# A change to a kernel

A Trainium2 kernel in raw Bass. Each change is traced through the code before it is run; then its result is given, and at the end why.

## The inputs

From the reference program:

~~~python
kernel_name = 'mk_lm_tower_d2_tok_ids512_r4_a0b03f'
~~~

The reference program's inputs, by name, type and shape:

~~~text
x: int32 [4, 512]
itok_BS_0_4999: int32 [4, 512]
fside_BS_numeric_value: float32 [4, 512]
mask_BS_i1_0: int32 [4, 512]
L0_tok_event_table: float32 [5000, 128]
L0_tok_value_table: float32 [1250, 128]
L0_tok_w1: float32 [1, 64]
L0_tok_b1: float32 [64]
L0_tok_w2: float32 [64, 128]
L0_tok_b2: float32 [128]
L0_attn_Wq: float32 [128, 128]
L0_attn_bq: float32 [128]
L0_attn_Wk: float32 [128, 128]
L0_attn_bk: float32 [128]
L0_attn_Wv: float32 [128, 128]
L0_attn_bv: float32 [128]
L0_attn_Wo: float32 [128, 128]
L0_attn_bo: float32 [128]
L0_ffn_Wq: float32 [128, 1024]
L0_ffn_bq: float32 [1024]
L0_ffn_keys: float32 [8, 2, 64, 64]
L0_ffn_w_down: float32 [4096, 128]
L0_ffn_w_up: float32 [4096, 128]
L1_attn_w_q: float32 [128, 512]
L1_attn_w_k: float32 [128, 512]
L1_attn_w_v: float32 [128, 512]
L1_attn_w_out: float32 [512, 128]
L1_attn_b_out: float32 [128]
L1_ffn_gate_weight: float32 [128, 16]
L1_ffn_w1: float32 [16, 128, 128]
L1_ffn_b1: float32 [16, 128]
L1_ffn_w2: float32 [16, 128, 128]
L1_ffn_b2: float32 [16, 128]
~~~

## The kernel

This version passes the check below. Parts that the changes do not touch are left out, as marked.

~~~python
import concourse.bass as bass
from concourse import mybir
from contextlib import ExitStack
# ... lines 4 to 11 stand in the diff
    B, S, D = 4, 512, 128
    TPB = S // P
    NT = B * TPB
    EPS = 1e-5
    HD = tok_w1.shape[0]
    H = 8
# ... lines 18 to 22 left out
    NK, TOP = 64, 8
    HK = H * TOP
    NU, NV = 128, 32
# ... lines 26 to 31 stand in the diff
    EMB = (0, 4, 5, 6)
    VD, VP = GP - 1, GP + 1
    LOGITS = (0, 1, 6)
    GATED = 9
    with ExitStack() as ctx:
        def sb(name, shape, dt=F32):
            return ctx.enter_context(nc.sbuf_tensor(name, shape, dt))
        def sem(name):
            return ctx.enter_context(nc.semaphore(name))
        bank = [ctx.enter_context(nc.psum_tensor(f"bank{i}", [P, 512], F32))[:, :] for i in range(2)]
# ... lines 42 to 47 stand in the diff
        mhalf = sb("mhalf", [P, TPB * H])
        phalf = sb("phalf", [P, TPB * H])
        def h_tile(t):
            return h[:, ds(t * D, D)]
        stats = sb("stats", [P, TPB, 6])
        mv = sb("mv", [P, TPB, 2])
        veps = sb("veps", [P, TPB])
        rstd = sb("rstd", [P, TPB])
        xn = sb("xn", [P, TPB, D])
        xnT = sb("xnT", [P, S])
# ... lines 58 to 67 left out
        wd_t = sb("wd", [P, NV * P])
        wu_t = sb("wu", [P, NV * D])
        wd = wd_t[:].rearrange("p (v u) -> p v u", v=NV)
# ... lines 71 to 74 left out
            def sb(self, name, shape, dt=F32):
                return self.stack.enter_context(nc.sbuf_tensor(name, shape, dt))
# ... lines 77 to 92 left out
        idx_v = sb("idx_v", [P, NT], I32)
        mask_i = sb("mask_i", [P, NT], I32)
        mask_f = sb("mask_f", [P, NT])
# ... lines 96 to 107 left out
        q4 = qkv0[:, :, 0:D].rearrange("p j (h d) -> p j h d", h=H)
        k4 = qkv0[:, :, D:2 * D].rearrange("p j (h d) -> p j h d", h=H)
        qa = q_aug[:].rearrange("p (j h) a -> p j h a", j=TPB)
# ... lines 111 to 157 stand in the diff
        wo1 = sD.sb("wo1", [P, H, D])
        wq1 = wd_t[:, 0:1024]
# ... lines 160 to 171 left out
        rmax = sE.sb("rmax", [P, 2, NT])
# ... lines 173 to 180 left out
        consts, v_zero = sem("consts_ready"), sem("v0_cleared")
# ... lines 182 to 186 left out
        class LN:
            def __init__(self, n):
                self.var = sem(n + "_var_ready")
                self.rstd = sem(n + "_rstd_ready")
                self.xn = sem(n + "_xn_ready")
                self.ps = sem(n + "_xnT_in_psum")
                self.sb = sem(n + "_xnT_in_sbuf")
        lnB, lnC, lnD, lnE = LN("lnB"), LN("lnC"), LN("lnD"), LN("lnE")
        class ATT:
            def __init__(self, n, mem, oT, group, scale):
                self.mem, self.oT, self.group, self.scale = mem, oT, group, scale
# ... lines 198 to 209 left out
                self.add = sem(n + "_h_added")
        a0, a1 = ATT("a0", mB, oT0, HPG, 1.0), ATT("a1", mD, oT1, 1, DH1 ** -0.5)
        qkv_ps, qkv_sb = sem("qkv_in_psum"), sem("qkv_in_sbuf")
        squares, dev_rdy, k_aug_rdy = sem("squares"), sem("q_centred"), sem("k_aug_ready")
        sig2, sigma, nf, enf, aug = sem("q_var"), sem("q_sigma"), sem("q_nf"), sem("q_exp_nf"), sem("aug_ready")
# ... lines 215 to 228 stand in the diff
        hid_ps, hid_sb, y_ps, y_add, b2_ps = sem("hid_in_psum"), sem("hid_ready"), sem("y_in_psum"), sem("y_added"), sem("b2_in_psum")
        seq_done = sem("sequence_done")
# ... lines 231 to 233 left out
        def _(sp):
# ... lines 235 to 253 left out
            sp.wait_ge(a0.add, B)
            sp.dma_start(vals_t[:, 0:1024], pk_wqT).then_inc(ld_pk, 16)
            sp.dma_start(vals_t[:, 1024:2048], pk_keys).then_inc(ld_pk, 16)
            sp.wait_ge(relu_rdy, NT * NV // IG)
# ... lines 258 to 260 left out
            sp.wait_ge(ffn_add, NT)
# ... lines 262 to 270 left out
        def _(pool):
# ... lines 272 to 276 left out
            nc.gpsimd.affine_select(out=ident[:], in_=ident[:], compare_op=ALU.not_equal, fill=1.0, base=0,
                                    pattern=[[-1, P]], channel_multiplier=1).then_inc(consts, 1)
            def gather(b):
                for t in range(b * TPB, (b + 1) * TPB):
                    for rows, idx, table in ((ev_rows, idx_e, event_table), (vv_rows, idx_v, value_table)):
                        nc.gpsimd.indirect_dma_start(
                            out=rows[:, t * D:(t + 1) * D], out_offset=None, in_=table,
                            in_offset=bass.IndirectOffsetOnAxis(ap=idx[:, t:t + 1].bitcast(U32), axis=0)).then_inc(gath[b], 16)
# ... lines 285 to 287 left out
            def rstd_step(ln, i, n):
                pool.wait_ge(ln.var, i + 1)
                nc.gpsimd.tensor_tensor(rstd[:, 0:n], veps[:, 0:n], mhalf[:, 0:n], ALU.pow).then_inc(ln.rstd, 1)
            def normalise(a, b):
                m = a.mem
                for s in range(UNITS):
# ... lines 294 to 296 left out
                    nc.gpsimd.tensor_tensor(m.en[:, s % 3, :], m.e[:, s % 3, :],
                                            m.rrec[:, s % 4:s % 4 + 1].to_broadcast([P, S]),
                                            ALU.mult).then_inc(a.nr, 1)
            def powers0(b):
                rstd_step(lnB, b, TPB)
                if isinstance(b, int) and b == 0:
# ... lines 303 to 308 left out
            with pool.Fori(0, B - 1) as b:
                normalise(a0, b)
# ... lines 311 to 359 stand in the diff
                rstd_step(lnD, b + 1, TPB)
            normalise(a1, B - 1)
            with pool.Fori(0, B) as b:
                rstd_step(lnE, b, TPB)
        @block.scalar
        def _(act):
            def copy_xnT(ln, i, n=S, src=None, dst=None):
                act.wait_ge(ln.ps, i + 1)
                nc.scalar.copy(xnT[:, 0:n] if dst is None else dst,
                               bank[7][:, 0:n]).then_inc(ln.sb, 1)
            def attention(a, b, next_ln=None):
# ... lines 371 to 385 left out
                def outT(g):
                    act.wait_ge(a.pv, b * UNITS + TPB * a.group * (g + 1))
                    nc.scalar.copy(a.oT[:, g, :], bank[4 + g % 2]).then_inc(a.ots, 1)
# ... lines 389 to 399 left out
            for b in range(B):
                nc.scalar.activation(tanhT[0:HD, b * S:(b + 1) * S], num_b[:, b * S:(b + 1) * S], ACT.Tanh,
                                     bias=b1c[:, 0:1], scale=w1c[:, 0:1]).then_inc(tanh_done, 1)
            def heads0(b):
# ... lines 404 to 411 left out
                nc.scalar.copy(k_st[:, :, :, 0, :].bitcast(F32R), k_aug[:].unsqueeze(2).to_broadcast([P, TPB * H, 2, AUG])).then_inc(st_hi, 1)
# ... lines 413 to 417 left out
                for n in range(H):
                    act.wait_ge(augT_ps, b * 2 * H + n + 1)
                    nc.scalar.copy(mB.kT[:, 0, n, :], bank[n % 4][:, :]).then_inc(augT_act, 1)
                    if n == 3:
                        act.wait_ge(nf, b + 1)
                        nc.scalar.activation(st0[:, 6], st0[:, 5], ACT.Exp, scale=-1.0).then_inc(enf, 1)
                act.wait_ge(aug, b + 1)
                nc.scalar.copy(q_st[:, :, 0:2, :].bitcast(F32R), q_aug[:].unsqueeze(2).to_broadcast([P, TPB * H, 2, AUG])).then_inc(st_hi, 1)
                for n in range(0, H, 2):
                    act.wait_ge(augT_ps, b * 2 * H + H + n + 1)
                    nc.scalar.copy(mB.qT[:, n, :], bank[n % 4][:, :]).then_inc(augT_act, 1)
            copy_xnT(lnB, 0)
            heads0(0)
            with act.Fori(0, B - 1) as b:
                attention(a0, b, lnB)
                heads0(b + 1)
            attention(a0, B - 1)
# ... lines 435 to 486 stand in the diff
                    if c >= 2:
                        act.wait_ge(vals_pool, t * VP + c)
# ... lines 489 to 519 stand in the diff
                    src = bank[n % 4][:, :]
                    if n < H:
                        nc.scalar.mul(mD.qT[:, n, :], src, a1.scale).then_inc(p1_hi, 1)
                    elif n < 2 * H:
                        nc.scalar.copy(mD.kT[:, 0, n - H, :], src).then_inc(p1_hi, 1)
                    else:
                        nc.scalar.copy(mD.v[:, n - 2 * H, :, 0:DH1],
                                       src.rearrange("p (h d) -> p h d", h=H)).then_inc(p1_hi, 1)
            copy_xnT(lnD, 0)
            heads1(0)
            with act.Fori(0, B - 1) as b:
# ... lines 531 to 533 left out
            for b in range(B):
                act.wait_ge(lnE.ps, b + 1)
                nc.scalar.copy(xnT[:], bank[7][:, :])
                nc.scalar.copy(xnT_all[:, b * S:(b + 1) * S], bank[7][:, :]).then_inc(lnE.sb, 1)
# ... lines 538 to 547 left out
            def keep_y0(e):
                act.wait_ge(y_ps, e + 1)
                nc.scalar.copy(y0[:, e, :], bank[2 + e % 2]).then_inc(y0_sb, 1)
            gelu(0, 0)
            act.wait_ge(affT_ps, 1)
            nc.scalar.copy(affT, bank[7][:, :]).then_inc(affT_sb, 1)
            for e in range(1, NE):
                gelu(0, e)
                keep_y0(e - 1)
                if e == GATED + 1:
                    act.wait_ge(gN_ps, 1)
                    nc.scalar.copy(gN, bank[6][:, :]).then_inc(gN_rdy, 1)
# ... lines 560 to 564 left out
        def _(dve):
            V = nc.vector
            def ln_stats(ln, first, n):
                for j in range(n):
                    V.bn_stats(stats[:, j, :], h_tile(first + j))
                dve.drain()
                for j in range(n):
                    V.bn_aggr(mv[:, j, :], stats[:, j, :])
                dve.drain()
                V.tensor_scalar(veps[:, 0:n], mv[:, 0:n, 1], EPS, None, ALU.add).then_inc(ln.var, 1)
            def ln_scale(ln, i, first, n):
                if ln is lnE and i:
                    dve.wait_ge(ln.ps, i)
                dve.wait_ge(ln.rstd, i + 1)
                for j in range(n):
                    last = V.tensor_scalar(xn[:, j, :], h_tile(first + j), mv[:, j, 0:1], rstd[:, j:j + 1],
                                           ALU.subtract, ALU.mult)
                last.then_inc(ln.xn, 1)
            def layer_norm(ln, i, first, n):
                ln_stats(ln, first, n)
                ln_scale(ln, i, first, n)
            def attention(a, b, next_ln=None):
# ... lines 587 to 596 left out
                def expT_lo(s):
                    hd, j = s // TPB, s % TPB
                    dve.wait_ge(a.hi, b * UNITS + s + 1)
                    part = m.eT[:, hd % 2, :, :, j * P:(j + 1) * P]
# ... lines 601 to 625 left out
            def embed(b):
                span = slice(b * S, (b + 1) * S)
# ... lines 628 to 636 left out
            def heads0(b, before=None):
# ... lines 638 to 680 left out
                V.tensor_tensor(st0[:, 5], st0[:, 3], st0[:, 4], ALU.mult).then_inc(nf, 1)
# ... lines 682 to 690 left out
                V.tensor_tensor(qa[:, :, :, 0:DH0], q4, wide(10), ALU.mult)
# ... lines 692 to 694 left out
                V.tensor_tensor(q_st[:, :, 2:4, :].bitcast(F32R), q_aug[:].unsqueeze(2).to_broadcast([P, TPB * H, 2, AUG]),
                                q_st[:, :, 0:2, :], ALU.subtract).then_inc(st_lo, 1)
# ... lines 697 to 700 left out
            layer_norm(lnB, 0, 0, TPB)
            heads0(0)
            with dve.Fori(0, B - 1) as b:
                attention(a0, b, lnB)
                heads0(b + 1, b)
            attention(a0, B - 1)
            residual(a0, B - 1)
# ... lines 708 to 723 stand in the diff
                dve.drain()
                V.tensor_tensor(pe_[:], b8[:], b8[:, :, 0:1].to_broadcast([P, H, TOP]),
                                ALU.subtract).then_inc(best, 1)
# ... lines 727 to 841 stand in the diff
                for n in range(2 * H + TPB):
                    if n == 2 * H and before is not None:
                        residual(a1, before)
                    dve.wait_ge(p1_hi, b * (2 * H + TPB) + n + 1)
                    src = bank[n % 4][:, :]
                    if n < H:
                        half = mD.qT[DH1:P, n, :]
                        V.scalar_tensor_tensor(half, src[DH1:P, :], a1.scale, half.bitcast(F32),
                                               ALU.mult, ALU.subtract).then_inc(p1_lo, 1)
                    elif n < 2 * H:
                        V.tensor_tensor(mD.kT[:, 1, n - H, :], src, mD.kT[:, 0, n - H, :].bitcast(F32),
                                        ALU.subtract).then_inc(p1_lo, 1)
                    else:
                        part = mD.v[:, n - 2 * H, :, :]
                        V.tensor_tensor(part[:, :, DH1:P], src.rearrange("p (h d) -> p h d", h=H),
                                        part[:, :, 0:DH1].bitcast(F32), ALU.subtract).then_inc(p1_lo, 1)
            layer_norm(lnD, 0, 0, TPB)
# ... lines 859 to 874 left out
            V.tensor_tensor(l3, l3, rmax[:, 0].unsqueeze(2).to_broadcast([P, NT, NE]),
                            ALU.subtract).then_inc(lg_exp_in, 1)
# ... lines 877 to 881 left out
            V.tensor_tensor(aff.rearrange("p j b e -> p (j b) e")[:, :, 0:NE], l3,
                            rmax[:, 1].unsqueeze(2).to_broadcast([P, NT, NE]), ALU.mult).then_inc(aff_rdy, 1)
            dve.wait_ge(affT_sb, 1)
            for r in range(CAP // 8):
                src = work if r else affT
# ... lines 887 to 928 left out
        def _(pe):
            mm, tp = nc.tensor.matmul, nc.tensor.transpose
            def transpose_xn(ln, i, n=TPB):
                pe.wait_ge(ln.xn, i + 1)
                for j in range(n):
                    last = tp(bank[7][:, j * P:(j + 1) * P], xn[:, j, :], ident[:])
                last.then_inc(ln.ps, 1)
# ... lines 936 to 967 left out
            def project(a, b, wo, bo):
                pe.wait_ge(a.ots, b * a.groups + a.groups)
                for j in range(TPB):
                    dst = bank[6][:, j * D:(j + 1) * D]
# ... lines 972 to 990 left out
            def heads0(b, before=None):
                pe.wait_ge(lnB.sb, b + 1)
                for j in range(TPB):
                    mm(bank[j][:, 0:3 * D], xnT[:, j * P:(j + 1) * P], wqkv0[:], start=True, stop=True).then_inc(qkv_ps, 1)
# ... lines 995 to 997 left out
                for n in range(2 * H):
# ... lines 999 to 1005 left out
                    for j in range(TPB):
                        row = j * H + n % H
                        src = q_st[:, row, :, :].rearrange("p q a -> p (q a)") if n >= H else \
# ... lines 1009 to 1016 left out
            with pe.Fori(0, B - 1) as b:
# ... lines 1018 to 1021 left out
            pe.wait_ge(bq_b, 1)
            pe.wait_ge(ld_pk, 48)
            for k, lhs in enumerate((wqT_s, bqb_s)):
                for q in range(2):
                    for n in range(H // 2):
                        hd = q * (H // 2) + n
                        last = mm(bank[2 * k + q][:, n * P:(n + 1) * P], lhs[:, hd, :], keys_s[:, hd, :],
                                  start=True, stop=True)
# ... lines 1030 to 1109 stand in the diff
                for part in range(2):
                    last = mm(bank[LOGITS[s % 3]][:, :], mD.qT[:, hd, j * P:(j + 1) * P], mD.kT[:, part, hd, :],
                              start=(part == 0), stop=(part == 1))
# ... lines 1113 to 1116 left out
            def heads1(b, before=None):
                pe.wait_ge(lnD.sb, b + 1)
                for n in range(2 * H + TPB):
                    if n == 2 * H and before is not None:
# ... lines 1121 to 1123 left out
                    if n < 2 * H:
                        w = (wq1, wk1)[n // H][:, (n % H) * P:(n % H + 1) * P]
                        last = mm(bank[n % 4][:, :], w, xnT[:], start=True, stop=True)
# ... lines 1127 to 1192 left out
def kernel(**inputs):
# ... lines 1194 to 1197 left out
    P, H, NK = 128, 8, 64
# ... lines 1199 to 1246 left out
~~~

## The check

Each version is built for the chip and then run in the instruction-level simulator with its race detector on. The run must end, and the outputs must be finite and agree with the reference within bounds. A version can fail by a data race, a semaphore race, a deadlock, NaN or inf, wrong values, a read of memory that it has not written, or a refusal by the build. The simulator fills memory that was never written with NaN and refuses most reads of bytes that still belong to an earlier tile.

## Change 1, to the kernel above

~~~diff
--- before.py
+++ after.py
@@ -4,8 +4,8 @@
 def tower(nc, x_idx, val_idx, num_rows, mask_idx, event_table, value_table, tok_w1, tok_b1, tok_w2b2,
           a0_wqkv, a0_bqkv, a0_wo, a0_bo, pk_wqT, pk_bq, pk_keys, pk_down, pk_up,
           a1_wq, a1_wk, a1_wv, a1_wo, a1_bo, moe_gate, moe_w1, moe_b1, moe_w2, moe_b2, out):
-    F32, BF16, F32R = mybir.dt.float32, mybir.dt.bfloat16, mybir.dt.float32r
-    I32, U32 = mybir.dt.int32, mybir.dt.uint32
+    F32, F16, F32R = mybir.dt.float32, mybir.dt.float16, mybir.dt.float32r
+    I32, U32, U16 = mybir.dt.int32, mybir.dt.uint32, mybir.dt.uint16
     ALU, ACT, AX = mybir.AluOpType, mybir.ActivationFunctionType, mybir.AxisListType
     ds = bass.ds
     P = 128
@@ -26,6 +26,9 @@
     HALF = P // 2
     GT = 16
     GP = HALF // GT
+    T2 = HALF // 2
+    P_UNIT = 1024.0
+    NG = NV // 4
     IG = 4
     NE, CAP = 16, S // 16 * 2
     EP = 32
@@ -42,6 +45,7 @@
         quad = ctx.enter_context(nc.psum_tensor("quad", [P, 4, 512], F32))
         bank += [quad[:, i, :] for i in range(4)]
         bank += [ctx.enter_context(nc.psum_tensor(f"bank{i}", [P, 512], F32))[:, :] for i in (6, 7)]
+        uvpT16 = bank[7].bitcast(F16)[:, 256:256 + 4 * P].rearrange("p (n t) -> p n t", n=4)
         h = sb("h", [P, NT * D])
         ident = sb("ident", [P, P])
         ones = sb("ones", [P, P])
@@ -111,47 +115,47 @@
         ka = k_aug[:].rearrange("p (j h) a -> p j h a", j=TPB)
         sB.close()
         sC = Scope()
-        relu_in = sC.sb("relu_in", [P, NV, P])
+        relu_in_t = sC.sb("relu_in", [P, 2, NV, P])
         vals_t = sC.sb("vals", [P, NV * P])
         vals = vals_t[:].rearrange("p (v t) -> p v t", v=NV)
-        one_u_t = sC.sb("one_u", [P, NU, HALF], BF16)
-        iota_u_t = sC.sb("iota_u", [P, NU, HALF], BF16)
-        one_u, iota_u = one_u_t[:], iota_u_t[:]
-        one_v = sC.sb("one_v", [P, NV, HALF], BF16)
-        w_v = sC.sb("w_v", [P, 3, 2, NV, HALF], BF16)
-        iota8 = sC.sb("iota8", [P, 1, TOP])
+        one_u = sC.sb("one_u", [P, T2, NU, 2], F16)
+        one_v = sC.sb("one_v", [P, T2, NV, 2], F16)
+        w_v = sC.sb("w_v", [P, T2, 2, 2, NV, 2], F16)
+        iota_u = sC.sb("iota_u", [P, NU, 2], F16)
+        iota8 = sC.sb("iota8", [P, TOP, HK], F16)
+        ident16 = sC.sb("ident16", [P, P], F16)
         wqT_s = vals_t[:, 0:1024].rearrange("p (h d) -> p h d", h=H)
         keys_s = vals_t[:, 1024:2048].rearrange("p (h n) -> p h n", h=H)
         bqb_s = vals_t[:, 2048:3072].rearrange("p (h t) -> p h t", h=H)
         keyw = sC.sb("keyw", [P, H * P])
-        keyb = sC.sb("keyb", [1, 2, H * P], F32R)
-        ones_r = sC.sb("ones_r", [1, P], F32R)
-        sc = sC.sb("sc", [P, H, 2, NK])
+        keyb = sC.sb("keyb", [P, H * P], F32R)
+        ones_r = sC.sb("ones_r", [P, P], F32R)
+        sc = sC.sb("sc", [P, 2, H, 2, NK])
         m8 = sC.sb("m8", [P, H, 2, TOP])
         i8 = sC.sb("i8", [P, H, 2, TOP], U32)
-        i8f = sC.sb("i8f", [P, H, TOP])
+        i8e = sC.sb("i8e", [P, 2, TOP, H, TOP], F16)
         g_sb = sC.sb("g_sb", [P, 3, GT * NV])
         pair_s = sC.sb("pair_s", [P, H, TOP, TOP])
         b8 = sC.sb("b8", [P, H, TOP])
-        bi = sC.sb("bi", [P, H, TOP], U32)
-        bab = sC.sb("bab", [P, 2, HK], U32)
-        ext = sC.sb("ext", [P, 2, HK, TOP])
-        ij = sC.sb("ij", [P, 2, HK])
-        jhi = sC.sb("jhi", [P, HK])
-        uvp = sC.sb("uvp", [P, 3, 2, HK])
+        bi = sC.sb("bi", [P, H, TOP], U16)
+        bab = sC.sb("bab", [P, 2, HK], U16)
+        ext = sC.sb("ext", [P, 2, TOP, HK], F16)
+        ij = sC.sb("ij", [P, 2, HK], F16)
+        jhi = sC.sb("jhi", [P, HK], F16)
+        uvp = sC.sb("uvp", [P, 4, 2, HK], F16)
+        p32 = sC.sb("p32", [P, HK])
         pe_ = sC.sb("pe_", [P, H, TOP])
         pz = sC.sb("pz", [P, 2, H])
-        uT = sC.sb("uT", [P, HALF], BF16)
-        vT = sC.sb("vT", [P, HALF], BF16)
-        pT = sC.sb("pT", [P, HALF])
-        pres = sC.sb("pres", [P, 2, HALF])
-        psp = sC.sb("psp", [P, 3, HALF], BF16)
+        uv = sC.sb("uv", [P, 2, 2, HALF], F16)
+        psp = sC.sb("psp", [P, 2, T2, 2, 2, 2], F16)
         sC.close()
-        def weigh_args(c, k, bank_copy):
+        def weigh_args(t, c, k, weights):
             tok = slice(c * GT + k * GT // 2, c * GT + (k + 1) * GT // 2)
             return (vals.rearrange("p v (q t) -> p v q t", q=2)[:, :, :, tok],
-                    relu_in[:].rearrange("p v (q t) -> p v q t", q=2)[:, :, :, tok],
-                    bank_copy.rearrange("p (t q v) -> p v q t", q=2, v=NV), ALU.mult)
+                    relu_in_t[:, t % 2].rearrange("p v (q t) -> p v q t", q=2)[:, :, :, tok],
+                    weights.rearrange("p (t q v) -> p v q t", q=2, v=NV), ALU.mult)
+        def xnT_tile(t):
+            return xnT[:, (t % TPB) * P:(t % TPB + 1) * P]
         sD = Scope()
         mD = AttentionMemory("a1", sD, 2)
         oT1 = sD.sb("oT1", [P, H, S])
@@ -215,14 +219,13 @@
         st_hi, st_lo, v0_hi, v0_lo = sem("stack_hi"), sem("stack_lo"), sem("v0_hi"), sem("v0_lo")
         augT_ps, augT_act, augT_dve = sem("augT_in_psum"), sem("augT_by_act"), sem("augT_by_dve")
         p1_ps, p1_hi, p1_lo = sem("proj1_in_psum"), sem("proj1_hi"), sem("proj1_lo")
-        bq_b, kw_ps, kw_sb = sem("bq_spread"), sem("keyw_in_psum"), sem("keyw_in_sbuf")
-        sc_ps, sc_sb, best, pexp, uvp_rdy = sem("scores_in_psum"), sem("scores_in_sbuf"), sem("best_ready"), sem("pexp"), sem("uvp_ready")
+        bq_b, kw_ps, kw_sb, kb_lo = sem("bq_spread"), sem("keyw_in_psum"), sem("keyw_in_sbuf"), sem("keyb_lo")
+        kb_zero = sem("keyb_cleared")
+        sc_ps, sc_sb, idx_rdy, i8e_rdy = sem("scores_in_psum"), sem("scores_in_sbuf"), sem("first_indices"), sem("indices_expanded")
+        best, pexp, uvp_rdy = sem("best_ready"), sem("pexp"), sem("uvp_ready")
         uvpT_ps, uvpT_sb, onehot = sem("uvpT_in_psum"), sem("uvpT_in_sbuf"), sem("onehot_ready")
-        g_cp, vals_pool = sem("g_copied"), sem("vals_by_pool")
-        kb_lo, xnT_in = sem("keyb_lo"), sem("xnT_for_inner")
-        i8f_rdy = sem("second_index_as_float")
-        place_rdy, ext_rdy, psp_rdy, w_second = sem("second_place_one_hot"), sem("second_index_picked"), sem("weight_parts_ready"), sem("second_half_weights")
-        g_ps, vals_rdy, in_ps, relu_rdy = sem("g_in_psum"), sem("vals_ready"), sem("inner_in_psum"), sem("relu_ready")
+        g_ps, g_cp, vals_rdy, vals_pool = sem("g_in_psum"), sem("g_copied"), sem("vals_ready"), sem("vals_by_pool")
+        in_ps, relu_rdy = sem("inner_in_psum"), sem("relu_ready")
         ffn_ps, ffn_add = sem("ffn_in_psum"), sem("ffn_added")
         lg_ps, lg_exp_in, lg_exp, aff_rdy = sem("gate_in_psum"), sem("gate_exp_in"), sem("gate_exp"), sem("aff_ready")
         affT_ps, affT_sb, gT_rdy, gN_ps, gN_rdy = sem("affT_in_psum"), sem("affT_in_sbuf"), sem("gT_ready"), sem("gN_in_psum"), sem("gN_ready")
@@ -311,49 +314,24 @@
                 powers0(b + 1)
             normalise(a0, B - 1)
             pool.wait_ge(a0.add, B)
-            nc.gpsimd.iota(iota_u, [[1, NU], [0, HALF]], base=0, channel_multiplier=0,
-                           allow_small_or_imprecise_dtypes=True).then_inc(consts, 1)
-            nc.gpsimd.iota(iota8[:], [[0, 1], [1, TOP]], base=0, channel_multiplier=0,
-                           allow_small_or_imprecise_dtypes=True).then_inc(consts, 1)
-            nc.gpsimd.memset(w_v[:], 0.0)
+            nc.gpsimd.iota(iota_u[:], [[1, NU], [0, 2]], base=0, channel_multiplier=0,
+                           allow_small_or_imprecise_dtypes=True)
+            nc.gpsimd.iota(iota8[:], [[1, TOP], [0, HK]], base=0, channel_multiplier=0,
+                           allow_small_or_imprecise_dtypes=True)
+            nc.gpsimd.tensor_copy(ident16[:], ident[:])
+            nc.gpsimd.memset(psp[:], 0.0)
             nc.gpsimd.memset(ones_r[:].bitcast(F32), 1.0).then_inc(consts, 1)
-            def pick_second(t):
-                pool.wait_ge(i8f_rdy, t + 1)
-                pool.wait_ge(place_rdy, t + 1)
-                nc.gpsimd.tensor_tensor(ext[:, 1].rearrange("p (h k) a -> p h k a", h=H),
-                                        ext[:, 1].rearrange("p (h k) a -> p h k a", h=H),
-                                        i8f[:].unsqueeze(2).to_broadcast([P, H, TOP, TOP]),
-                                        ALU.mult).then_inc(ext_rdy, 1)
-            def weights_second(t):
-                pool.drain()
-                pool.wait_ge(psp_rdy, t + 1)
-                for n in range(2):
-                    tok = slice(n * HALF // 2, (n + 1) * HALF // 2)
-                    for k in range(1, 3):
-                        last = nc.gpsimd.tensor_tensor(w_v[HALF:P, k, 1, :, tok], one_v[HALF:P, :, tok],
-                                                       psp[HALF:P, k, tok].unsqueeze(1).to_broadcast([HALF, NV, HALF // 2]),
-                                                       ALU.mult)
-                    last.then_inc(w_second, 1)
-                pool.drain()
             def weigh_second(t):
                 for n, (c, k, slot) in enumerate(((0, 0, 2), (0, 1, 0), (1, 1, 1), (2, 1, 0), (3, 1, 1))):
                     pool.wait_ge(g_cp, t * VP + n + 1)
-                    nc.gpsimd.tensor_tensor(*weigh_args(c, k, g_sb[:, slot, :])).then_inc(vals_pool, 1)
-            rstd_step(lnC, 0, 1)
-            rstd_step(lnC, 1, 1)
-            rstd_step(lnC, 2, 1)
-            pick_second(0)
-            weights_second(0)
-            with pool.Fori(0, NT - 3) as t:
+                    if n == 0:
+                        pool.wait_ge(relu_rdy, (t + 1) * NG)
+                    nc.gpsimd.tensor_tensor(*weigh_args(t, c, k, g_sb[:, slot, :])).then_inc(vals_pool, 1)
+            rstd_step(lnC, 0, TPB)
+            for t in range(NT):
                 weigh_second(t)
-                pick_second(t + 1)
-                rstd_step(lnC, t + 3, 1)
-                weights_second(t + 1)
-            for t in range(NT - 3, NT - 1):
-                weigh_second(t)
-                pick_second(t + 1)
-                weights_second(t + 1)
-            weigh_second(NT - 1)
+                if t % TPB == 0 and t // TPB + 1 < B:
+                    rstd_step(lnC, t // TPB + 1, TPB)
             rstd_step(lnD, 0, TPB)
             with pool.Fori(0, B - 1) as b:
                 normalise(a1, b)
@@ -435,52 +413,52 @@
             for n in range(2):
                 act.wait_ge(kw_ps, n + 1)
                 nc.scalar.copy(keyw[:, n * 512:(n + 1) * 512], bank[n][:, :]).then_inc(kw_sb, 1)
+            act.wait_ge(kb_zero, 1)
             for n in range(2):
                 act.wait_ge(kw_ps, n + 3)
-                nc.scalar.copy(keyb[:, 0, n * 512:(n + 1) * 512], bank[2 + n][0:1, :]).then_inc(kw_sb, 1)
-            def relu_inner(t):
-                if not (isinstance(t, int) and t == 0):
-                    act.wait_ge(vals_rdy, t * VD)
-                    act.wait_ge(vals_pool, t * VP)
-                for g in range(NV // IG):
-                    act.wait_ge(in_ps, t * (NV // IG) + g + 1)
-                    nc.scalar.activation(relu_in[:, IG * g:IG * g + IG, :],
+                nc.scalar.copy(keyb[0:1, n * 512:(n + 1) * 512], bank[2 + n][0:1, :]).then_inc(kw_sb, 1)
+            def copy_xnT_tile(t):
+                copy_xnT(lnC, t, P, dst=xnT_tile(t))
+            def copy_scores(t):
+                if t >= 2:
+                    act.wait_ge(idx_rdy, t - 1)
+                for q in range(2):
+                    act.wait_ge(sc_ps, t * 2 + q + 1)
+                    nc.scalar.copy(sc[:, t % 2, 4 * q:4 * q + 4].rearrange("p h a n -> p (h a n)"),
+                                   bank[q][:, :]).then_inc(sc_sb, 1)
+            def relu_inner(t, first, last):
+                if first == 0 and t >= 2:
+                    act.wait_ge(vals_rdy, (t - 1) * VD)
+                    act.wait_ge(vals_pool, (t - 1) * VP)
+                for g in range(first, last):
+                    act.wait_ge(in_ps, t * NG + g + 1)
+                    nc.scalar.activation(relu_in_t[:, t % 2, IG * g:IG * g + IG, :],
                                          bank[g % 2][:, :].rearrange("p (v t) -> p v t", v=IG),
-                                         ACT.Relu).then_inc(relu_rdy, 1)
+                                         ACT.Relu, scale=1.0 / P_UNIT).then_inc(relu_rdy, 1)
+            def expand_indices(t):
+                act.wait_ge(idx_rdy, t + 1)
+                if t:
+                    act.wait_ge(uvp_rdy, t)
+                for s in range(2):
+                    last = nc.scalar.copy(i8e[:, s], i8[:, :, s, :].rearrange("p h a -> p a h")
+                                          .unsqueeze(3).to_broadcast([P, TOP, H, TOP]))
+                last.then_inc(i8e_rdy, 1)
             def softmax_exp(t):
                 act.wait_ge(best, t + 1)
                 nc.scalar.activation(pe_[:], pe_[:], ACT.Exp).then_inc(pexp, 1)
-            def xnT_for_inner(t):
-                if not (isinstance(t, int) and t == 0):
-                    act.wait_ge(in_ps, t * (NV // IG))
-                nc.scalar.copy(xnT[:, 0:P], xnT[:, P:2 * P]).then_inc(xnT_in, 1)
-            def copy_xnT_tile(t):
-                copy_xnT(lnC, t, P, dst=xnT[:, P:2 * P])
             def copy_uvpT(t):
                 act.wait_ge(uvpT_ps, t + 1)
-                for dst, c in ((uT, 1), (vT, 2), (pT, 3)):
-                    for q in range(2):
-                        last = nc.scalar.copy(dst[q * HALF:(q + 1) * HALF, :],
-                                              bank[7][q * HALF:(q + 1) * HALF,
-                                                      c * P + q * HALF:c * P + (q + 1) * HALF])
+                if t >= 2:
+                    act.wait_ge(onehot, (t - 1) * GP)
                 for q in range(2):
                     rows = slice(q * HALF, (q + 1) * HALF)
-                    last = nc.scalar.copy(psp[rows, 0], bank[7][rows, 3 * P + q * HALF:3 * P + (q + 1) * HALF])
+                    src = uvpT16[rows, :, q * HALF:(q + 1) * HALF]
+                    nc.scalar.copy(uv[rows, t % 2], src[:, 0:2])
+                    last = nc.scalar.copy(psp[rows, t % 2, :, :, q, :].rearrange("p t k a -> p k t a"),
+                                          src[:, 2:4].rearrange("p k (t a) -> p k t a", a=2))
                 last.then_inc(uvpT_sb, 1)
-            def copy_scores(t):
-                if not (isinstance(t, int) and t == 0):
-                    act.wait_ge(best, t)
-                for q in range(2):
-                    act.wait_ge(sc_ps, t * 2 + q + 1)
-                    nc.scalar.copy(sc[:, 4 * q:4 * q + 4].rearrange("p h a n -> p (h a n)"),
-                                   bank[q][:, :]).then_inc(sc_sb, 1)
-            def second_index(t):
-                act.wait_ge(best, t + 1)
-                if not (isinstance(t, int) and t == 0):
-                    act.wait_ge(ext_rdy, t)
-                nc.scalar.copy(i8f[:], i8[:, :, 1, :]).then_inc(i8f_rdy, 1)
-            def copy_weights(t):
-                for c in range(GP):
+            def copy_weights(t, first, last):
+                for c in range(first, last):
                     act.wait_ge(g_ps, t * GP + c + 1)
                     if c == 0:
                         nc.scalar.copy(g_sb[:, 2, :], quad[:, 0, :]).then_inc(g_cp, 1)
@@ -489,31 +467,35 @@
                     nc.scalar.copy(g_sb[:, c % 2, :], quad[:, 2 * (c % 2) + 1, :]).then_inc(g_cp, 1)
             copy_xnT_tile(0)
             copy_scores(0)
-            act.drain()
-            xnT_for_inner(0)
-            relu_inner(0)
             copy_xnT_tile(1)
+            copy_scores(1)
+            relu_inner(0, 0, NG)
+            expand_indices(0)
             softmax_exp(0)
-            second_index(0)
-            copy_scores(1)
+            copy_xnT_tile(2)
+            copy_scores(2)
             copy_uvpT(0)
-            act.drain()
-            xnT_for_inner(1)
-            with act.Fori(0, NT - 2) as t:
-                copy_weights(t)
-                copy_xnT_tile(t + 2)
-                softmax_exp(t + 1)
-                second_index(t + 1)
-                copy_scores(t + 2)
-                copy_uvpT(t + 1)
-                relu_inner(t + 1)
-                xnT_for_inner(t + 2)
-            copy_weights(NT - 2)
-            softmax_exp(NT - 1)
-            second_index(NT - 1)
-            copy_uvpT(NT - 1)
-            relu_inner(NT - 1)
-            copy_weights(NT - 1)
+            expand_indices(1)
+            softmax_exp(1)
+            copy_uvpT(1)
+            for t in range(NT):
+                copy_weights(t, 0, 2)
+                if t + 3 < NT:
+                    copy_xnT_tile(t + 3)
+                    copy_scores(t + 3)
+                copy_weights(t, 2, GP)
+                if t + 1 < NT:
+                    relu_inner(t + 1, 0, 2)
+                if t + 2 < NT:
+                    expand_indices(t + 2)
+                if t + 1 < NT:
+                    relu_inner(t + 1, 2, 4)
+                if t + 2 < NT:
+                    softmax_exp(t + 2)
+                if t + 1 < NT:
+                    relu_inner(t + 1, 4, NG)
+                if t + 2 < NT:
+                    copy_uvpT(t + 2)
             def heads1(b):
                 for n in range(2 * H + TPB):
                     act.wait_ge(p1_ps, b * (2 * H + TPB) + n + 1)
@@ -708,16 +690,22 @@
             dve.drain()
             dve.wait_ge(ld_pk, 48)
             V.tensor_copy(bqb_s, bq_s[:].unsqueeze(2).to_broadcast([P, H, P])).then_inc(bq_b, 1)
-            def half_max():
+            def half_max(t):
+                dve.wait_ge(sc_sb, 2 * t + 2)
                 for n in range(2 * H):
-                    V.max(m8[:, n // 2, n % 2, :], sc[:, n // 2, n % 2, :])
-                dve.drain()
-            def half_index(q):
+                    V.max(m8[:, n // 2, n % 2, :], sc[:, t % 2, n // 2, n % 2, :])
+                dve.drain()
+            def half_index(t, q):
+                if q == 0 and t:
+                    dve.wait_ge(i8e_rdy, t)
                 for n in range(q * H, q * H + H):
-                    V.max_index(i8[:, n // 2, n % 2, :], m8[:, n // 2, n % 2, :], sc[:, n // 2, n % 2, :])
+                    last = V.max_index(i8[:, n // 2, n % 2, :], m8[:, n // 2, n % 2, :], sc[:, t % 2, n // 2, n % 2, :])
+                if q:
+                    last.then_inc(idx_rdy, 1)
             def pair_scores():
                 V.tensor_tensor(pair_s[:], m8[:, :, 0, :].unsqueeze(3).to_broadcast([P, H, TOP, TOP]),
                                 m8[:, :, 1, :].unsqueeze(2).to_broadcast([P, H, TOP, TOP]), ALU.add)
+                dve.drain()
             def pair_best():
                 for n in range(H):
                     V.max(b8[:, n, :], pair_s[:, n].rearrange("p a b -> p (a b)"))
@@ -727,115 +715,101 @@
                 for n in range(H):
                     V.max_index(bi[:, n, :], b8[:, n, :], pair_s[:, n].rearrange("p a b -> p (a b)"))
                 dve.drain()
-            def expert_numbers(t, ln_tile=None):
-                if ln_tile is not None:
-                    V.bn_stats(stats[:, 0, :], h_tile(ln_tile))
+            def expert_numbers(t):
+                both = [P, 2, HK]
                 flat = bi[:].rearrange("p h k -> p (h k)")
                 V.tensor_scalar(bab[:, 1], flat, TOP - 1, None, ALU.bitwise_and)
                 V.tensor_scalar(bab[:, 0], flat, 3, None, ALU.logical_shift_right)
                 dve.wait_ge(pexp, t + 1)
                 V.tensor_reduce(pz[:, 0], pe_[:], AX.X, ALU.add)
                 dve.drain()
-                for s in (1, 0):
-                    last = V.tensor_tensor(ext[:, s], bab[:, s].unsqueeze(2).to_broadcast([P, HK, TOP]),
-                                           iota8[:].to_broadcast([P, HK, TOP]), ALU.is_equal)
-                    if s:
-                        last.then_inc(place_rdy, 1)
+                V.tensor_tensor(ext[:], bab[:].unsqueeze(2).to_broadcast([P, 2, TOP, HK]),
+                                iota8[:].unsqueeze(1).to_broadcast([P, 2, TOP, HK]), ALU.is_equal)
                 V.reciprocal(pz[:, 1], pz[:, 0])
-                if ln_tile is not None:
-                    V.bn_aggr(mv[:, 0, :], stats[:, 0, :])
-                dve.drain()
-                if ln_tile is not None:
-                    V.tensor_scalar(veps[:, 0:1], mv[:, 0:1, 1], EPS, None, ALU.add).then_inc(lnC.var, 1)
-                V.tensor_tensor(ext[:, 0].rearrange("p (h k) a -> p h k a", h=H),
-                                ext[:, 0].rearrange("p (h k) a -> p h k a", h=H),
-                                i8[:, :, 0, :].unsqueeze(2).to_broadcast([P, H, TOP, TOP]), ALU.mult)
-                V.tensor_tensor(uvp[:, 2].rearrange("p q (h k) -> p q h k", h=H),
-                                pe_[:].unsqueeze(1).to_broadcast([P, 2, H, TOP]),
-                                pz[:, 1].unsqueeze(1).unsqueeze(3).to_broadcast([P, 2, H, TOP]), ALU.mult)
-                dve.drain()
-                V.tensor_reduce(ij[:, 0], ext[:, 0], AX.X, ALU.add)
-                dve.wait_ge(ext_rdy, t + 1)
-                V.tensor_reduce(ij[:, 1], ext[:, 1], AX.X, ALU.add)
+                dve.drain()
+                dve.wait_ge(i8e_rdy, t + 1)
+                V.tensor_tensor(ext[:], ext[:], i8e[:].rearrange("p s a h k -> p s a (h k)"), ALU.mult)
+                V.scalar_tensor_tensor(p32[:].rearrange("p (h k) -> p h k", h=H), pe_[:], P_UNIT,
+                                       pz[:, 1].unsqueeze(2).to_broadcast([P, H, TOP]), ALU.mult, ALU.mult)
+                dve.drain()
+                V.tensor_tensor(ext[:, :, 0:4], ext[:, :, 0:4], ext[:, :, 4:8], ALU.add)
+                if t:
+                    dve.wait_ge(uvpT_ps, t)
+                V.tensor_copy(uvp[:, 2], p32[:].unsqueeze(1).to_broadcast(both))
+                dve.drain()
+                V.tensor_tensor(ext[:, :, 0:2], ext[:, :, 0:2], ext[:, :, 2:4], ALU.add)
+                V.tensor_tensor(uvp[:, 3], p32[:].unsqueeze(1).to_broadcast(both), uvp[:, 2], ALU.subtract)
+                dve.drain()
+                V.tensor_tensor(ij[:], ext[:, :, 0], ext[:, :, 1], ALU.add)
                 dve.drain()
                 V.tensor_scalar(jhi[:], ij[:, 1], float(NV), None, ALU.is_ge)
                 dve.drain()
-                both = [P, 2, HK]
                 V.scalar_tensor_tensor(uvp[:, 0], ij[:, 0:1].to_broadcast(both), 2.0,
                                        jhi[:].unsqueeze(1).to_broadcast(both), ALU.mult, ALU.add)
-                if not (isinstance(t, int) and t == NT - 1):
-                    dve.wait_ge(sc_sb, 2 * (t + 2))
                 V.scalar_tensor_tensor(uvp[:, 1], jhi[:].unsqueeze(1).to_broadcast(both), -float(NV),
                                        ij[:, 1:2].to_broadcast(both), ALU.mult, ALU.add).then_inc(uvp_rdy, 1)
-            def one_hots(t, meanwhile=None):
-                if not (isinstance(t, int) and t == NT - 1):
-                    half_max()
+            def token_pairs(row, n, values):
+                return row.rearrange("p (t a) -> p t a", a=2).unsqueeze(2).to_broadcast([P, n, values, 2])
+            def one_hots(t):
                 dve.wait_ge(uvpT_sb, t + 1)
-                V.tensor_tensor(pres[:, 0], pT[:], psp[:, 0], ALU.subtract)
-                dve.drain()
-                V.tensor_copy(psp[:, 1], pres[:, 0])
-                dve.drain()
-                V.tensor_tensor(psp[:, 2], pres[:, 0], psp[:, 1], ALU.subtract)
-                V.tensor_tensor(one_v[:], iota_u[:, 0:NV, :], vT[:].unsqueeze(1).to_broadcast([P, NV, HALF]),
-                                ALU.is_equal).then_inc(psp_rdy, 1)
-                if meanwhile is not None:
-                    meanwhile()
-                dve.drain()
-                for k in range(3):
-                    for q in range(2 if k == 0 else 1):
-                        rows = slice(q * HALF, (q + 1) * HALF)
-                        V.tensor_tensor(w_v[rows, k, q], one_v[rows],
-                                        psp[rows, k].unsqueeze(1).to_broadcast([HALF, NV, HALF]), ALU.mult)
+                V.tensor_tensor(one_v[:], iota_u[:, 0:NV].unsqueeze(1).to_broadcast([P, T2, NV, 2]),
+                                token_pairs(uv[:, t % 2, 1], T2, NV), ALU.is_equal)
+                dve.drain()
+                V.tensor_tensor(w_v[:].rearrange("p t k q v a -> p t (k q) v a"),
+                                one_v[:].unsqueeze(2).to_broadcast([P, T2, 4, NV, 2]),
+                                psp[:, t % 2].rearrange("p t k q a -> p t (k q) a").unsqueeze(3).to_broadcast([P, T2, 4, NV, 2]),
+                                ALU.mult)
+                n = GT // 2
                 for c in range(GP):
-                    tok = slice(c * GT, (c + 1) * GT)
-                    V.tensor_tensor(one_u[:, :, tok], iota_u[:, :, tok],
-                                    uT[:, tok].unsqueeze(1).to_broadcast([P, NU, GT]),
+                    V.tensor_tensor(one_u[:, c * n:(c + 1) * n], iota_u[:].unsqueeze(1).to_broadcast([P, n, NU, 2]),
+                                    token_pairs(uv[:, t % 2, 0, c * GT:(c + 1) * GT], n, NU),
                                     ALU.is_equal).then_inc(onehot, 1)
             def weigh(t, c):
                 dve.wait_ge(g_ps, t * GP + c + 1)
                 if c == 1:
-                    dve.wait_ge(relu_rdy, (t + 1) * (NV // IG))
-                V.tensor_tensor(*weigh_args(c, 0, quad[:, 2 * (c % 2), :])).then_inc(vals_rdy, 1)
+                    dve.wait_ge(relu_rdy, (t + 1) * NG)
+                V.tensor_tensor(*weigh_args(t, c, 0, quad[:, 2 * (c % 2), :])).then_inc(vals_rdy, 1)
             def ffn_residual(t):
                 dve.wait_ge(ffn_ps, t + 1)
                 V.tensor_tensor(h_tile(t), h_tile(t), bank[6][:, 0:D], ALU.add).then_inc(ffn_add, 1)
+            V.memset(keyb[:].bitcast(F32), 0.0).then_inc(kb_zero, 1)
             for n in range(2):
                 dve.wait_ge(kw_sb, n + 3)
-                part = keyb[:, :, n * 512:(n + 1) * 512]
-                V.tensor_tensor(part[:, 1], bank[2 + n][0:1, :], part[:, 0].bitcast(F32), ALU.subtract).then_inc(kb_lo, 1)
-            dve.wait_ge(consts, 4)
-            layer_norm(lnC, 0, 0, 1)
-            dve.wait_ge(sc_sb, 2)
-            ln_stats(lnC, 1, 1)
-            ln_scale(lnC, 1, 1, 1)
-            half_max()
-            half_index(0)
-            half_index(1)
-            pair_scores()
-            dve.drain()
-            pair_best()
-            expert_numbers(0, 2)
-            one_hots(0, lambda: ln_scale(lnC, 2, 2, 1))
-            def spread_and_best(t, ln_tile=None):
+                cols = slice(n * 512, (n + 1) * 512)
+                V.tensor_tensor(keyb[32:33, cols], bank[2 + n][0:1, :], keyb[0:1, cols].bitcast(F32),
+                                ALU.subtract).then_inc(kb_lo, 1)
+            layer_norm(lnC, 0, 0, TPB)
+            dve.wait_ge(consts, 2)
+            for t in range(2):
+                half_max(t)
+                half_index(t, 0)
+                half_index(t, 1)
+                pair_scores()
+                pair_best()
+                expert_numbers(t)
+            for t in range(NT):
+                one_hots(t)
+                if t:
+                    ffn_residual(t - 1)
+                ahead = t + 2 < NT
+                if t % TPB == 0 and t // TPB + 1 < B:
+                    ln_stats(lnC, t + TPB, TPB)
+                if ahead:
+                    half_max(t + 2)
                 weigh(t, 1)
-                half_index(0)
+                if ahead:
+                    half_index(t + 2, 0)
                 weigh(t, 2)
-                half_index(1)
-                pair_scores()
+                if ahead:
+                    half_index(t + 2, 1)
+                    pair_scores()
                 weigh(t, 3)
-                dve.drain()
-                pair_best()
-                expert_numbers(t + 1, ln_tile)
-            with dve.Fori(0, NT - 3) as t:
-                spread_and_best(t, t + 3)
-                one_hots(t + 1, lambda: ln_scale(lnC, t + 3, t + 3, 1))
-                ffn_residual(t)
-            for t in range(NT - 3, NT - 1):
-                spread_and_best(t)
-                one_hots(t + 1)
-                ffn_residual(t)
-            for c in range(1, GP):
-                weigh(NT - 1, c)
+                if ahead:
+                    pair_best()
+                    expert_numbers(t + 2)
+                if t % TPB == 0 and t // TPB + 1 < B:
+                    dve.wait_ge(lnC.ps, t + TPB)
+                    ln_scale(lnC, t // TPB + 1, t + TPB, TPB)
             ffn_residual(NT - 1)
             dve.drain()
             def heads1(b, before=None):
@@ -1030,80 +1004,82 @@
                     last.then_inc(kw_ps, 1)
             pe.wait_ge(kw_sb, 4)
             pe.wait_ge(kb_lo, 2)
-            pe.wait_ge(consts, 4)
+            pe.wait_ge(consts, 2)
             pe.wait_ge(ld_exp, 32)
-            def scores(t):
+            def scores(t, inner_done):
+                pe.wait_ge(lnC.xn, t // TPB + 1)
+                if t >= 2:
+                    pe.wait_ge(uvpT_sb, t - 1)
+                tp(bank[7][:, 0:P], xn[:, t % TPB, :], ident[:]).then_inc(lnC.ps, 1)
                 pe.wait_ge(lnC.sb, t + 1)
-                if not (isinstance(t, int) and t == 0):
-                    pe.wait_ge(relu_rdy, NV // IG if isinstance(t, int) and t == 1 else (t - 1) * (NV // IG))
+                if inner_done:
+                    pe.wait_ge(relu_rdy, inner_done * NG)
+                elif t:
+                    pe.wait_ge(sc_sb, 2 * t)
                 for q in range(2):
                     span = slice(q * 512, (q + 1) * 512)
-                    mm(bank[q][:, :], xnT[:, P:2 * P], keyw[:, span], start=True, stop=False)
-                    mm(bank[q][:, :], ones_r[:], keyb[:, 0, span], start=False, stop=False)
-                    mm(bank[q][:, :], ones_r[:], keyb[:, 1, span], start=False, stop=True).then_inc(sc_ps, 1)
+                    mm(bank[q][:, :], xnT_tile(t), keyw[:, span], start=True, stop=False)
+                    mm(bank[q][:, :], ones_r[:], keyb[:, span], start=False, stop=True).then_inc(sc_ps, 1)
             def transpose_uvp(t):
                 pe.wait_ge(uvp_rdy, t + 1)
-                for n in range(3):
-                    last = tp(bank[7][:, (n + 1) * P:(n + 2) * P], uvp[:, n].rearrange("p q k -> p (q k)"), ident[:])
+                if t:
+                    pe.wait_ge(uvpT_sb, t)
+                for n in range(4):
+                    last = tp(uvpT16[:, n], uvp[:, n].rearrange("p q k -> p (q k)"), ident16[:])
                 last.then_inc(uvpT_ps, 1)
             def inner(t, newest):
-                pe.wait_ge(xnT_in, t + 1)
-                for g in range(NV // IG):
-                    if newest is None:
-                        pe.wait_ge(relu_rdy, t * (NV // IG) + g - 1)
-                    elif g < 2:
+                for g in range(NG):
+                    if newest is not None and g < 2:
                         pe.wait_ge(sc_sb, newest * 2 + g + 1)
                     else:
-                        pe.wait_ge(relu_rdy, t * (NV // IG) + g - 1)
+                        pe.wait_ge(relu_rdy, t * NG + g - 1)
                     for q in range(IG):
-                        last = mm(bank[g % 2][:, q * P:(q + 1) * P], wd[:, IG * g + q, :], xnT[:, 0:P],
+                        last = mm(bank[g % 2][:, q * P:(q + 1) * P], wd[:, IG * g + q, :], xnT_tile(t),
                                   start=True, stop=True)
                     last.then_inc(in_ps, 1)
-            def spread(t):
-                for c in range(GP):
+            def spread(t, first, last):
+                for c in range(first, last):
                     pe.wait_ge(onehot, t * GP + c + 1)
-                    if c % 2 == 0:
-                        pe.wait_ge(w_second, 2 * t + c // 2 + 1)
+                    if c < 2 and t:
+                        pe.wait_ge(g_cp, t * VP)
+                        pe.wait_ge(vals_rdy, t * VD)
                     if c >= 2:
                         pe.wait_ge(g_cp, t * VP + c)
-                    if c >= 3:
-                        pe.wait_ge(vals_rdy, t * VD + c - 2)
+                    if c == 3:
+                        pe.wait_ge(vals_rdy, t * VD + 1)
                     for i in range(GT):
                         half_pair = GT // 2
-                        out_cols = slice(i % half_pair * 2 * NV, (i % half_pair + 1) * 2 * NV)
-                        for k in range(3):
-                            last = mm(quad[:, 2 * (c % 2) + i // half_pair, out_cols], one_u[:, :, c * GT + i],
-                                      w_v[:, k, :, :, c * GT + i].rearrange("p q v -> p (q v)"),
-                                      start=(k == 0), stop=(k == 2))
-                    last.then_inc(g_ps, 1)
-            def combine(t, between=None):
+                        cols = slice(i % half_pair * 2 * NV, (i % half_pair + 1) * 2 * NV)
+                        pair = c * GT + i
+                        for k in range(2):
+                            made = mm(quad[:, 2 * (c % 2) + i // half_pair, cols], one_u[:, pair // 2, :, pair % 2],
+                                      w_v[:, pair // 2, k, :, :, pair % 2].rearrange("p q v -> p (q v)"),
+                                      start=(k == 0), stop=(k == 1))
+                    made.then_inc(g_ps, 1)
+            def combine(t):
                 pe.wait_ge(vals_rdy, (t + 1) * VD)
                 pe.wait_ge(vals_pool, (t + 1) * VP)
+                if t:
+                    pe.wait_ge(ffn_add, t)
                 for v in range(NV):
-                    if v == 3 * NV // 4 and between is not None:
-                        between()
                     last = mm(bank[6][:, 0:D], vals[:, v, :], wu[:, v, :], start=(v == 0), stop=(v == NV - 1))
                 last.then_inc(ffn_ps, 1)
-            def next_scores(t):
-                if not (isinstance(t, int) and t == 1):
-                    pe.wait_ge(uvpT_sb, t - 1)
-                transpose_xn(lnC, t, 1)
-                scores(t)
-            transpose_xn(lnC, 0, 1)
-            scores(0)
-            inner(0, 0)
-            next_scores(1)
+            scores(0, 0)
+            scores(1, 0)
+            inner(0, 1)
             transpose_uvp(0)
-            with pe.Fori(0, NT - 2) as t:
-                spread(t)
-                next_scores(t + 2)
-                combine(t, lambda: transpose_uvp(t + 1))
-                inner(t + 1, t + 2)
-            spread(NT - 2)
-            combine(NT - 2, lambda: transpose_uvp(NT - 1))
-            inner(NT - 1, None)
-            spread(NT - 1)
-            combine(NT - 1)
+            scores(2, 1)
+            transpose_uvp(1)
+            for t in range(NT):
+                spread(t, 0, 2)
+                if t + 3 < NT:
+                    scores(t + 3, t + 1)
+                spread(t, 2, GP)
+                if t + 1 < NT:
+                    inner(t + 1, t + 3 if t + 3 < NT else None)
+                combine(t)
+                if t + 2 < NT:
+                    transpose_uvp(t + 2)
             pe.wait_ge(ld_a1, 64)
             def logits1(s):
                 hd, j = s // TPB, s % TPB
~~~

### Trace

1. Hunks in order.
 - Dtypes: BF16 goes; F16 and U16 come in.
 - Constants T2=32, P_UNIT=1024, NG=NV//4=8. `uvpT16` is an F16 view of `bank[7]`.
 - Scope sC: `relu_in_t` doubled, `one_u/one_v/w_v/psp` in F16 with token pairs, `uvp` in F16, small `iota_u`, `ident16`, `keyb`/`ones_r` on 128 partitions, `sc` doubled, `i8e`, `uv`, `p32`.
 - Semaphores: `kb_zero`, `idx_rdy`, `i8e_rdy` added; `xnT_in`, `i8f_rdy`, `place_rdy`, `ext_rdy`, `psp_rdy`, `w_second` removed.
 - Pool: constants rewritten, `pick_second` and `weights_second` removed, full unroll, `rstd_step(lnC, ., TPB)`.
 - ACT: `copy_scores` three tiles ahead, `expand_indices`, a split `relu_inner`, new prologue.
 - DVE: index arithmetic in F16, LN per four tiles, loop over NT=16.
 - PE: `scores` now holds the transpose of xn; two matmul parts; new prologue.

2. Space. `relu_in` grows by 16 KiB and `sc` by 2*4096-4096 = 4 KiB. `iota_u` falls from 16 KiB to 512 bytes, `w_v` from 24 to 16 KiB, and `keyb` from 8 to 4 KiB. The scope does not grow appreciably, so no sum is needed.

3. Constants. `consts` gets +1 from the ident `affine_select` and +1 from the `ones_r` memset, so 2 matches `wait_ge(consts, 2)`. `iota_u`, `iota8`, `ident16` and the `psp` memset precede the incrementing memset on Pool. The old `w_v` memset held the same place, each Q7 core takes its instructions in order, and the semaphore needs all eight. Closed.

4. `keyb`. Does every contracted row hold data? DVE memsets all 128 rows and raises `kb_zero`. ACT waits for it and writes row 0, and DVE writes row 32 after `kw_sb` 3 and 4. `ones_r` is 1 on all rows. The product is hi+lo plus zeros. The subtraction has both inputs at partition 0 and only its output in another quadrant, so it is not the two-SBUF-input hazard. It holds.

5. Bank 7 layout. `bank[7].bitcast(F16)[:, 256:768]` is bytes 512 to 1536, and the xn transpose uses fp32 columns 0:128, bytes 0 to 512. The bytes are disjoint, but the bank is shared. The Trainium skill page on PSUM reports a collision whenever two engines use one bank and quadrant at once, even at other columns. PE must therefore not transpose xn while ACT reads uvpT. The guard is in `scores`: `if t >= 2: pe.wait_ge(uvpT_sb, t - 1)`. It stands before `tp(bank[7][:, 0:P], ...).then_inc(lnC.ps, 1)`. It prevents a collision; whether its value can be reached in time needs the ACT order.

6. First trips on PE.
 - `scores(0, 0)`: lnC.xn>=1, tp, lnC.ps=1, wait lnC.sb>=1, sc_ps=2.
 - `scores(1, 0)`: lnC.ps=2, wait lnC.sb>=2 and sc_sb>=2, sc_ps=4.
 - `inner(0, 1)`: g=0 waits sc_sb>=3, g=1 waits sc_sb>=4, later g wait relu_rdy>=g-1; in_ps=8.
 - `transpose_uvp(0)`: waits uvp_rdy>=1, then uvpT_ps=1.
 - `scores(2, 1)`: lnC.xn>=1 holds, then waits uvpT_sb>=1 before its tp.

7. First trips on ACT.
 - `copy_xnT_tile(0)` needs lnC.ps>=1; `copy_scores(0)` gives sc_sb=2.
 - `copy_xnT_tile(1)` needs lnC.ps>=2; `copy_scores(1)` gives sc_sb=4.
 - `relu_inner(0, 0, NG)` gives relu_rdy=8.
 - `expand_indices(0)` needs idx_rdy>=1 from DVE and gives i8e_rdy=1; `softmax_exp(0)` needs best>=1 and gives pexp=1.
 - `copy_xnT_tile(2)` calls `copy_xnT(lnC, 2, P, ...)`, whose first line is `act.wait_ge(ln.ps, i + 1)`, so lnC.ps>=3.
 - Only after that come `copy_scores(2)` and `copy_uvpT(0)`; the latter is what raises uvpT_sb to 1.

8. Can lnC.ps reach 3 otherwise? Its increments for this stage are the one tp per `scores` call; the earlier `transpose_xn(lnC, ...)` calls are removed. Two have happened. The third is in `scores(2, 1)`, behind uvpT_sb>=1. The increment of uvpT_sb is `last.then_inc(uvpT_sb, 1)` in `copy_uvpT`, whose first call is behind lnC.ps>=3 in ACT's stream. PE waits for ACT's copy_uvpT(0), and ACT waits for PE's third transpose. Both are waits in straight program order with no alternative path.

9. Does DVE help? In its prologue it finishes `expert_numbers(0)`, raising uvp_rdy to 1, so PE does reach step 6's last line. For t=1 it reaches `dve.wait_ge(pexp, 2)` at the latest, which needs `softmax_exp(1)` on ACT, behind the same stop. Pool waits on g_cp>=1, from `copy_weights(0)`, also behind it. Neither writes uvpT_sb or lnC.ps. The cycle stays closed.

10. The old prologue, for comparison: PE ran only `next_scores(1)` before `transpose_uvp(0)`, and its t=1 case skipped the uvpT_sb wait. Tile 2 came inside the loop, as `copy_xnT_tile(t + 2)` after `copy_uvpT(0)`. The new prologue moved tile 2 ahead of `copy_uvpT(0)` on ACT while the guard stayed.

11. Remaining places, briefly. At PE t=0, `scores(3, 1)` waits uvpT_sb>=2, which ACT would supply before its loop. At t=1, `scores(4, 2)` needs 3, supplied at the end of ACT trip 0. The steady loop is consistent; only the prologue locks. Bank 0/1 reuse by `scores(3)` over `scores(2)` has no sc_sb wait, but the uvpT_sb wait follows `copy_scores(2)` on ACT. The last trips with newest None wait relu_rdy>=8(t+1)-1 for g=0, which covers bank 0. xnT slot (t+3)%4 was last read by inner(t-1), ahead of the transpose on PE.

12. Build. The `w_v` multiply looks wide, but `psp` has strides t=8, kq=2, which merge, leaving (t k q), v, a. `one_v` merges v with a. No F16 `tensor_reduce` remains; the folds are `tensor_tensor` adds. No refusal follows from the printed lines.

13. Weighing. The circular wait between PE `scores(2, 1)` and ACT `copy_xnT_tile(2)` is met on every schedule, before any tile's weights are spread. Nothing earlier in the traced prologue shows a race or unwritten read. The forecast is a deadlock.

Verdict before the run: it deadlocks (chance of passing: 3 in 100).

### Result

The version deadlocked.

~~~text
DeadlockException: Deadlock detected!
simulate(): machine quiescent with 9 timeline(s) still parked — deadlock:
  Core 0: ACT waits for PE, PE waits for ACT.
  The program has branches, so an instruction said to be still to come may never run.
  Core 0: ACT is stuck at I-1514 (TensorCopy, kernel.py:346): lnC_xnT_in_psum (Sem125) is 2 and must be >= 3. PE I-8146 (Matmult, kernel.py:1013) would add 1, but PE is stuck at it; 13 more instructions would add to it.
  Core 0: PE is stuck at I-8146 (Matmult, kernel.py:1013): uvpT_in_sbuf (Sem194) is 0 and must be >= 1. ACT I-1524 (TensorCopy, kernel.py:457) would add 1, but comes 7 instructions after I-1514, where ACT is stuck; 15 more instructions would add to it.
  Core 0: DVE is stuck at I-3924 (TensorReduce, kernel.py:724): pexp (Sem191) is 1 and must be >= 2. ACT I-1530 (Activation, kernel.py:448) would add 1, but comes 11 instructions after I-1514, where ACT is stuck; 14 more instructions would add to it.
  Core 0: PL is stuck at I-476 (EventSemaphore, just before kernel.py:329): g_copied (Sem197) is 0 and must be >= 1. ACT I-1537 (TensorCopy, kernel.py:464) would add 1, but comes 16 instructions after I-1514, where ACT is stuck; 79 more instructions would add to it.
  Core 0: SP is stuck at I-75 (DMACopy, kernel.py:261): relu_ready (Sem201) is 8 and must be >= 128. ACT I-1555 (Activation
~~~

## Trying a fix

Step 8 found this cycle: ACT I-1514 is `copy_xnT_tile(2)`, with lnC_xnT_in_psum at 2 of 3. PE I-8146 is the transpose in `scores(2, 1)`, with uvpT_in_sbuf at 0 of 1. With the bank 7 guard kept as it is, ACT has to run `copy_uvpT(0)` first.

~~~diff
--- before.py
+++ after.py
@@ -473,7 +473,7 @@
             expand_indices(0)
             softmax_exp(0)
+            copy_uvpT(0)
             copy_xnT_tile(2)
             copy_scores(2)
-            copy_uvpT(0)
             expand_indices(1)
             softmax_exp(1)
~~~

`copy_uvpT(0)` needs only uvpT_ps at 1, which PE raises before `scores(2, 1)`. Then uvpT_sb reaches 1, the third transpose runs and `copy_xnT_tile(2)` follows. `copy_scores(2)` still precedes `copy_uvpT(1)`, so `scores(3, 1)` stays ordered after its reads of banks 0 and 1. No buffer or count changes. The remaining risk is a race or wrong value in the rewritten main loop, which the stopped run never reached; its printed waits close on a recount. Chance of passing: 80 in 100.

The patched version passed the check.

The run confirms that the reordered prologue completes, passes the race detector and gives values within bounds; it was not run on a chip. The patch cures the cycle by moving one ACT call. It removes no wait and gives up no part of the change or overlap that could have run, since the guard on PE already put tile 2's transpose after `copy_uvpT(0)`. The printed code shows no second place to mend.

## Why change 1 failed

The deciding rule comes from the code: each engine's waits stand in program order, and neither increment has another source that can run first. Before the change, only tiles 0 and 1 were transposed ahead of `transpose_uvp(0)`, both without the guard, and ACT reached tile 2 after `copy_uvpT(0)`. A chip would hang too, since the Trainium skill's page on debugging hangs lists an unsatisfiable set of semaphore waits as a cause; it was not run there.

The trace in hindsight. The forecast was right. Step 8 decided it, on the values set out in steps 6 and 7. Step 9's reading of DVE and Pool is confirmed as well. Step 10's "only `next_scores(1)`" is too narrow: the old PE prologue also ran `transpose_xn(lnC, 0, 1)`, `scores(0)` and `inner(0, 0)` before `transpose_uvp(0)`. None of these waited for uvpT_sb, so the comparison stands. The patched version bears out step 11's view that the steady loop does not lock, and step 12's that the build accepts the wide F16 multiply. It also passes with step 4's `keyb` rows and step 11's ordering of banks 0 and 1 unchanged.

To carry over. When a prologue is deepened so that one more tile is prefetched, list each engine's first-trip calls in order and check that every wait, one that guards a shared PSUM bank included, is met by a call that does not itself stand behind the waiting instruction, directly or through another engine.
